# A change to a kernel

A Trainium2 kernel in Tile for eight cores. Each change is traced through the code before it is run; then its result is given, and at the end why.

## The inputs

From the reference program:

~~~python
kernel_name = 'mk_flamingo_gated_d1_seqx_r4_e72141'
~~~

The reference program's inputs, by name, type and shape, before any split over the cores:

~~~text
x: bfloat16 [8, 512, 256]
ctx_512: bfloat16 [8, 1601, 128]
g_xattn: bfloat16 [1]
g_ffn: bfloat16 [1]
L0_xattn_Wk: bfloat16 [256, 256]
L0_xattn_bk: bfloat16 [256]
L0_xattn_Wq: bfloat16 [256, 256]
L0_xattn_bq: bfloat16 [256]
L0_xattn_Wv: bfloat16 [256, 256]
L0_xattn_bv: bfloat16 [256]
L0_xattn_Wck: bfloat16 [128, 256]
L0_xattn_bck: bfloat16 [256]
L0_xattn_Wcq: bfloat16 [256, 256]
L0_xattn_bcq: bfloat16 [256]
L0_xattn_Wcv: bfloat16 [128, 256]
L0_xattn_bcv: bfloat16 [256]
L0_xattn_Wp: bfloat16 [256, 256]
L0_xattn_bp: bfloat16 [256]
L0_ffn_router_W: bfloat16 [2, 256, 6]
L0_ffn_router_b: bfloat16 [2, 6]
L0_ffn_gate_bias: bfloat16 [2, 6]
L0_ffn_exp_Wup: bfloat16 [6, 256, 256]
L0_ffn_exp_bup: bfloat16 [6, 256]
L0_ffn_exp_Wg: bfloat16 [6, 256, 256]
L0_ffn_exp_bg: bfloat16 [6, 256]
L0_ffn_exp_Wdown: bfloat16 [6, 256, 256]
L0_ffn_exp_bdown: bfloat16 [6, 256]
L0_ffn_share_Wup: bfloat16 [256, 512]
L0_ffn_share_bup: bfloat16 [512]
L0_ffn_share_Wg: bfloat16 [256, 256]
L0_ffn_share_bg: bfloat16 [256]
L0_ffn_share_Wdown: bfloat16 [256, 256]
L0_ffn_share_bdown: bfloat16 [256]
L0_ffn_norm_w: bfloat16 [2, 256]
~~~

## The kernel

This version passes the check below. Parts that the changes do not touch are left out, as marked.

~~~python
import concourse.bass as bass
from concourse import mybir
BF = mybir.dt.bfloat16
F32 = mybir.dt.float32
I32 = mybir.dt.int32
H16 = mybir.dt.float16
F32R = mybir.dt.float32r
AF = mybir.ActivationFunctionType
OP = mybir.AluOpType
AX = mybir.AxisListType
PSUM = bass.MemoryType.PSUM
T = 512
NK = 1601
NKT = 13
SAFE2 = (60.0 / 0.25) ** 2
H = 16
E = 6
# ... lines 18 to 20 left out
def kernel(tc, ins, outs):
    nc = tc.nc
    out = outs[0]
    ctxs = []
    def pool(**kw):
        c = tc.tile_pool(**kw)
        p = c.__enter__()
        ctxs.append(c)
        return p
    cst = pool(name="cst", bufs=1)
    wrk = pool(name="wrk", bufs=2)
    pp = pool(name="pp", bufs=5)
    ps_s = pool(name="ps_s", bufs=2, space=PSUM)
    ps_a = pool(name="ps_a", bufs=1, space=PSUM)
    ps_m = pool(name="ps_m", bufs=2, space=PSUM)
    def mm_tile(shape, dt=F32):
        return ps_m.tile(shape, dt, name="mm", tag="mm")
    ident = cst.tile([128, 128], BF, name="ident")
    nc.gpsimd.memset(ident[:], 0.0)
    nc.gpsimd.affine_select(out=ident[:], in_=ident[:], compare_op=OP.not_equal, fill=1.0, base=0,
                            pattern=[[-1, 128]], channel_multiplier=1)
    rows1 = cst.tile([8, 128], BF, name="rows1")
# ... lines 43 to 84 stand in the diff
    ld(out=rows2[0:12, :], in_=ins["L0_ffn_exp_bup"][:, :].rearrange("e (c p) -> (e c) p", p=128))
    ld(out=rows2[12:24, :], in_=ins["L0_ffn_exp_bg"][:, :].rearrange("e (c p) -> (e c) p", p=128))
    ld(out=rows2[24:28, :], in_=ins["L0_ffn_share_bup"][:].rearrange("(c p) -> c p", p=128))
    ld(out=rows2[28:30, :], in_=ins["L0_ffn_share_bg"][:].rearrange("(c p) -> c p", p=128))
    ld(out=rows2[30:32, :], in_=ins["L0_xattn_bv"][:].rearrange("(c p) -> c p", p=128))
    ld(out=rows2[32:34, :], in_=ins["L0_xattn_bcv"][:].rearrange("(c p) -> c p", p=128))
    bprow = cst.tile([1, 256], BF, name="bprow")
    ld(out=bprow[:], in_=ins["L0_xattn_bp"][:].unsqueeze(0))
    bdn = cst.tile([8, 256], BF, name="bdn")
    ld(out=bdn[0:6, :], in_=ins["L0_ffn_exp_bdown"][:, :])
    ld(out=bdn[6:7, :], in_=ins["L0_ffn_share_bdown"][:].unsqueeze(0))
    ld(out=bdn[7:8, :], in_=ins["L0_ffn_share_bdown"][:].unsqueeze(0))
    gts = cst.tile([128, 2], BF, name="gts")
    ld(out=gts[:, 0:1], in_=ins["g_xattn"][:].partition_broadcast(128))
    ld(out=gts[:, 1:2], in_=ins["g_ffn"][:].partition_broadcast(128))
    rbb = cst.tile([128, 2, 2, 6], BF, name="rbb")
    ld(out=rbb[:, :, 0, :], in_=ins["L0_ffn_router_b"][:, :].partition_broadcast(128))
    ld(out=rbb[:, :, 1, :], in_=ins["L0_ffn_gate_bias"][:, :].partition_broadcast(128))
    nwb = cst.tile([128, 2, 256], BF, name="nwb")
    ld(out=nwb[:], in_=ins["L0_ffn_norm_w"][:, :].partition_broadcast(128))
    rw = cst.tile([128, 2, 2, 6], BF, name="rw")
    ld(out=rw[:], in_=ins["L0_ffn_router_W"][:, :, :].rearrange("j (c p) e -> p j c e", p=128))
    pt = mm_tile([128, 16], BF)
    nc.tensor.transpose(pt[:, 0:8], rows1[:], ident[0:8, 0:8])
    bqk = cst.tile([128, 8], F32, name="bqk")
    nc.vector.tensor_copy(bqk[:], pt[:, 0:8])
    def rsqrt(dst, src, n, tag):
        hb = wrk.tile([128, n], F32, name="rs_h", tag="rs_h" + tag)
        nc.vector.tensor_scalar(hb[:], src, -0.5, None, op0=OP.mult)
        i = wrk.tile([128, n], I32, name="rs_i", tag="rs_i" + tag)
# ... lines 115 to 125 stand in the diff
        n = len(srcs)
        mv = wrk.tile([128, n, 2], F32, name="ln_mv", tag="ln_mv" + tag)
        for i in range(n):
            st = wrk.tile([128, 6], F32, name="ln_st", tag="ln_st")
            nc.vector.bn_stats(st[:], srcs[i])
            nc.vector.bn_aggr(mv[:, i, :], st[:])
        ve = wrk.tile([128, n], F32, name="ln_ve", tag="ln_ve" + tag)
        nc.vector.tensor_scalar(ve[:], mv[:, :, 1], 1e-5, None, op0=OP.add)
        r = wrk.tile([128, n], F32, name="ln_r", tag="ln_r" + tag)
        rsqrt(r[:], ve[:], n, tag)
# ... lines 136 to 155 stand in the diff
        nc.scalar.activation(dst, src, AF.Identity, bias=bqk[:, col:col + 1])
    qz = {k: [cst.tile([128, 2, 8, 256], H16, name=f"qz{k}{G}") for G in range(2)] for k in "sc"}
    kT = {"s": [cst.tile([128, T], H16, name=f"kT{G}") for G in range(2)],
          "c": [cst.tile([128, NKT * 128], H16, name=f"ckT{G}") for G in range(2)]}
    for G in range(2):
        nc.gpsimd.memset(kT["c"][G][:, NK:], 0.0)
    vS = cst.tile([128, 4, H, 17], H16, name="vS")
# ... lines 163 to 202 stand in the diff
                nc.tensor.matmul(p[:, u, :], xnT[:, c, 128 * (t + u):128 * (t + u) + 128], wv[:, c, :],
                                 start=(c == 0), stop=(c == 1))
        nc.vector.tensor_copy(vS[:, t:t + 2, :, 0:16], p[:].rearrange("p t (h d) -> p t h d", d=16))
    def proj_vc(t):
        m = min(2, NKT - t)
        p = mm_tile([128, 2, 256])
# ... lines 209 to 305 stand in the diff
        blocks = [("c", kt, q0, W) for kt in range(NKT)]
# ... lines 307 to 357 stand in the diff
            m = wrk.tile([128, 32], F32, name="mx", tag="mx", bufs=1)
            for h in range(16):
                G = h // 8
                lq = {k: qz[k][G][:, qt // 2, h % 8, 128 * (qt % 2):128 * (qt % 2) + 128] for k in "sc"}
                n = 128 * qt + 128
# ... lines 363 to 369 stand in the diff
                nc.vector.tensor_reduce(m[:, h:h + 1], st[:, 0:n], op=OP.max, axis=AX.X)
                mc = wrk.tile([128, 4], F32, name="mxc", tag="mxc")
                for q in range(4):
                    nq = 512 if q < 3 else NK - 1536
                    if q % 2 == 0:
                        sc = ps_s.tile([128, 4, 256], F32, name="sc", tag="sc")
                        s1 = sc[:].rearrange("p a b -> p (a b)")
                    o = 512 * (q % 2)
                    nc.tensor.matmul(s1[:, o:o + nq], lq["c"], kT["c"][G][:, 512 * q:512 * q + nq], start=True, stop=True)
                    nc.vector.tensor_reduce(mc[:, q:q + 1], s1[:, o:o + nq], op=OP.max, axis=AX.X)
                nc.vector.tensor_reduce(m[:, 16 + h:17 + h], mc[:], op=OP.max, axis=AX.X)
            mb = wrk.tile([128, 32], BF, name="mxb", tag="mxb", bufs=1)
            nc.vector.tensor_scalar(mb[:], m[:], -1.0, None, op0=OP.mult)
            pm = mm_tile([32, 128], BF)
            nc.tensor.transpose(pm[:], mb[:], ident[:])
            nc.vector.tensor_copy(mT[:, 128 * qt:128 * qt + 128], pm[:])
        return mT
    def attn_post(q0, y, res):
        W, nt = 256, 2
        yT = wrk.tile([128, 2, W], H16, name="yT", tag="yT")
        pty = mm_tile([128, 2, W], H16)
        for u in range(nt):
            for c in range(2):
                nc.tensor.transpose(pty[:, c, 128 * u:128 * u + 128], y[:, u, 128 * c:128 * c + 128], identh[:])
        nc.vector.tensor_copy(yT[:], pty[:])
        x1 = wrk.tile([128, nt, 256], F32, name="x1", tag="x1")
        for u in range(nt):
            po = mm_tile([128, 256])
            for c in range(2):
                nc.tensor.matmul(po[:], yT[:, c, 128 * u:128 * u + 128], wp[:, c, :], start=(c == 0), stop=False)
            nc.tensor.matmul(po[:], ones_r[:], brow[:], start=False, stop=True)
            nc.vector.scalar_tensor_tensor(x1[:, u, :], po[:], tg[:, 0:1], x_sb[:, q0 // 128 + u, :],
                                           op0=OP.mult, op1=OP.add)
        xf = wrk.tile([128, nt, 256], F32, name="xf", tag="xf")
        layernorm([xf[:, u, :] for u in range(nt)], [x1[:, u, :] for u in range(nt)], "b")
        res.append((x1, xf))
    def to_T(xf, W):
        nt = W // 128
        xfT = wrk.tile([128, 2, W], F32, name="xfT", tag="xfT", bufs=1)
        xfR = wrk.tile([128, 2, W], F32R, name="xfR", tag="xfR", bufs=1)
        ptx = mm_tile([128, 2, W])
        for u in range(nt):
            for c in range(2):
                nc.tensor.transpose(ptx[:, c, 128 * u:128 * u + 128], xf[:, u, 128 * c:128 * c + 128], identf[:])
        nc.vector.tensor_copy(xfR[:], ptx[:])
        nc.scalar.copy(xfT[:], ptx[:])
        return xfT, xfR
    def ffn(x1, xf, q0, W, ob, tail):
        nt = W // 128
        for j in range(2):
            xfT, xfR = to_T(xf, W)
            pg = mm_tile([128, nt, 8])
            for u in range(nt):
                for c in range(2):
                    nc.tensor.matmul(pg[:, u, 0:6], xfT[:, c, 128 * u:128 * u + 128], rwf[:, j, c, :],
                                     start=(c == 0), stop=(c == 1))
            yield
            gb = wrk.tile([128, nt, 2, 8], F32, name="gb", tag="gb")
            nc.vector.memset(gb[:, :, :, 6:8], -1e30)
            nc.vector.tensor_tensor(gb[:, :, 0, 0:6], pg[:, :, 0:6],
                                    rbb[:, j, 0, :].unsqueeze(1).to_broadcast([128, nt, 6]), op=OP.add)
            nc.vector.tensor_tensor(gb[:, :, 1, 0:6], gb[:, :, 0, 0:6],
                                    rbb[:, j, 1, :].unsqueeze(1).to_broadcast([128, nt, 6]), op=OP.add)
# ... lines 433 to 436 left out
            wb = wrk.tile([128, nt, 8], H16, name="wb", tag="wb")
            for u in range(nt):
                nc.vector.max(m8[:, u, :], gb[:, u, 1, :])
                nc.vector.tensor_scalar(selw[:, u, :], gb[:, u, 1, 0:6], m8[:, u, 1:2], 0.5, op0=OP.is_ge, op1=OP.mult)
            nc.vector.tensor_tensor(gm[:], selw[:], gb[:, :, 0, 0:6], op=OP.mult)
            nc.vector.tensor_reduce(sm[:], gm[:], op=OP.add, axis=AX.X)
            nc.vector.tensor_tensor(gm[:], gb[:, :, 0, 0:6], sm[:].unsqueeze(2).to_broadcast([128, nt, 6]), op=OP.subtract)
            nc.scalar.activation(gm[:], gm[:], AF.Tanh)
            nc.vector.scalar_tensor_tensor(wb[:, :, 0:6], gm[:], 1.0, selw[:], op0=OP.add, op1=OP.mult)
            nc.vector.memset(wb[:, :, 6:8], 1.0)
            ptw = mm_tile([8, W], H16)
            for u in range(nt):
                nc.tensor.transpose(ptw[:, 128 * u:128 * u + 128], wb[:, u, :], identh[:])
            wT = wrk.tile([8, W], H16, name="wT", tag="wT")
            nc.vector.tensor_copy(wT[:], ptw[:])
            yield
            wB = wrk.tile([128, E, W], F32, name="wB", tag="wB", bufs=1)
            for e in range(0, E, 2):
                pw = mm_tile([128, 2, W])
                for u in range(2):
                    nc.tensor.matmul(pw[:, u, :], sel[:, e + u, :], wT[:], start=True, stop=True)
                if tail:
                    nc.scalar.copy(wB[:, e:e + 2, :], pw[:])
                else:
                    nc.vector.tensor_scalar(wB[:, e:e + 2, :], pw[:], 0.5, None, op0=OP.mult)
            yield
            z = ps_a.tile([128, nt, 256], F32, name="z", tag="z")
            nc.tensor.matmul(z[:].rearrange("p a b -> p (a b)"), zrow[:, 0:128], zrow[:, 0:nt * 256],
                             start=True, stop=False, skip_group_check=True)
            for u in range(nt):
                nc.tensor.matmul(z[:, u, :], wT[:, 128 * u:128 * u + 128], bdn[:], start=False, stop=False,
# ... lines 468 to 476 stand in the diff
                        lambda ic: (swd if tail else swdh)[:, ic, :], 24 + 2 * q, 28)
            def stage_up(e):
                up, gw, dn, bu, bg = wsel(e)
                if tail:
                    sct = ps_s.tile([128, 4, 256], F32, name="sc", tag="sc")
                    ph = sct[:, 0:2, :]
                    pgt = sct[:, 2:4, :]
                else:
                    ph = mm_tile([128, 2, W])[:]
                    pgt = None
                for ic in range(2):
                    for hc in range(2):
                        nc.tensor.matmul(ph[:, ic, :], up(hc, ic), xfR[:, hc, :], start=(hc == 0), stop=(hc == 1))
# ... lines 490 to 514 stand in the diff
                                                       hb[:, jc, :].bitcast(F32), op0=OP.add, op1=OP.mult)
                    if e < E:
                        nc.gpsimd.tensor_tensor(gh[:], gh[:], wbe, op=OP.mult)
                    nc.vector.scalar_tensor_tensor(av[:], sg[:], 1.0, gh[:], op0=OP.add, op1=OP.mult)
                return av
            def stage_down(e, av):
                up, gw, dn, bu, bg = wsel(e)
                for u in range(nt):
                    for ic in range(2):
                        nc.tensor.matmul(z[:, u, :], av[:, ic, 128 * u:128 * u + 128], dn(ic), start=False,
                                         stop=False, skip_group_check=True)
            order = [6, 7, 0, 1, 2, 3, 4, 5]
            hbs, avs = {}, {}
            for i in range(len(order) + 2):
                if i < 8:
                    hbs[i] = stage_up(order[i])
                    yield
                if 1 <= i < 9:
                    avs[i - 1] = stage_gate(order[i - 1], *hbs.pop(i - 1))
                    yield
# ... lines 535 to 541 stand in the diff
                st = wrk.tile([128, 6], F32, name="rm_st", tag="rm_st")
                nc.vector.bn_stats(st[:], yz[:, u, :])
                nc.vector.bn_aggr(mv[:, u, :], st[:])
            ms = wrk.tile([128, nt], F32, name="ms", tag="ms")
            nc.vector.tensor_tensor(ms[:], mv[:, :, 0], mv[:, :, 0], op=OP.mult)
            nc.vector.scalar_tensor_tensor(ms[:], ms[:], 1e-6, mv[:, :, 1], op0=OP.add, op1=OP.add)
            r = wrk.tile([128, nt], F32, name="rm_r", tag="rm_r")
            rsqrt(r[:], ms[:], nt, "c")
            xf = wrk.tile([128, nt, 256], F32, name="xf2", tag=f"xf2{j}", bufs=1)
            for u in range(nt):
                nc.vector.scalar_tensor_tensor(xf[:, u, :], yz[:, u, :], r[:, u:u + 1], nwb[:, j, :],
                                               op0=OP.mult, op1=OP.mult)
        for u in range(nt):
            nc.vector.scalar_tensor_tensor(ob[:, 256 * u:256 * u + 256], xf[:, u, :], tg[:, 1:2], x1[:, u, :],
                                           op0=OP.mult, op1=OP.add)
    def gather(ob, slot, q0, W):
        nt = W // 128
        ev = every[:, slot, :, 0:nt * 256]
        with tc.collective(replica_groups=[list(range(8))], shared_outs=[ev], sems=1) as cc:
            (recv,) = cc.sems
            cc.remote_dma_broadcast_einops(ev, ob[:], remote_sem=recv, repeat="R p f -> S p R f")
            cc.wait_inc(recv, 16, acquire=[ev])
        for b in range(8):
            nc.sync.dma_start(out=out[b, q0:q0 + W, :].rearrange("(u p) c -> p u c", p=128),
                              in_=ev[:, b, :].rearrange("p (u c) -> p u c", c=256))
    def weave(main, fill, ratio):
        credit = 0.0
        alive = True
        for _ in main:
            credit += ratio
            while alive and credit >= 1.0:
                credit -= 1.0
                try:
                    next(fill)
                except StopIteration:
                    alive = False
        if alive:
            for _ in fill:
                pass
    def chain(*gs):
        for g in gs:
            yield from g
# ... lines 584 to 592 stand in the diff
        for _ in attention(1, ysB, mT):
            pass
    attn_post(0, y0, r)
    obs = [cst.tile([128, 512], BF, name=f"ob{i}") for i in range(2)]
    weave(attention(1, y1), ffn(r[0][0], r[0][1], 0, 256, obs[0], False), 0.85)
    gather(obs[0], 0, 0, 256)
    nc.vector.copy_predicated(y1[:], flag_m[:].unsqueeze(2).to_broadcast([128, 2, 256]), ysB[:])
    attn_post(256, y1, r)
    for _ in ffn(r[1][0], r[1][1], 256, 256, obs[1], True):
        pass
    gather(obs[1], 0, 256, 256)
    for c in reversed(ctxs):
        c.__exit__(None, None, None)
~~~

## The check

Each version is built for the chip and then run in the instruction-level simulator with its race detector on. The run must end, and the outputs must be finite and agree with the reference within bounds. A version can fail by a data race, a semaphore race, a deadlock, NaN or inf, wrong values, a read of memory that it has not written, or a refusal by the build. The simulator fills memory that was never written with NaN and refuses most reads of bytes that still belong to an earlier tile. Tile gives a tile its slot at its first write; tiles of one tag take their slots in the order in which the code first writes them, while other ready work may be reordered; a deadlock over slots is found when the kernel is built.

## Change 1, to the kernel above

~~~diff
--- before.py
+++ after.py
@@ -43,42 +43,42 @@
     ctx_sb = cst.tile([128, NKT, 128], BF, name="ctx_sb")
     nc.vector.memset(ctx_sb[:, 12, :], 0.0)
     identh = cst.tile([128, 128], H16, name="identh")
-    nc.vector.tensor_copy(identh[:], ident[:])
-    identf = cst.tile([128, 128], F32, name="identf")
-    nc.vector.tensor_copy(identf[:], ident[:])
+    nc.gpsimd.memset(identh[:], 0.0)
+    nc.gpsimd.affine_select(out=identh[:], in_=identh[:], compare_op=OP.not_equal, fill=1.0, base=0,
+                            pattern=[[-1, 128]], channel_multiplier=1)
     ones_r = cst.tile([1, 128], H16, name="ones_r")
     nc.vector.memset(ones_r[:], 1.0)
     zrow = cst.tile([1, 512], BF, name="zrow")
     nc.vector.memset(zrow[:], 0.0)
     blk = cst.tile([128, 8], F32, name="blk")
     nc.vector.tensor_reduce(blk[:], ident[:].rearrange("p (a b) -> p a b", b=16), op=OP.add, axis=AX.X)
-    blkb = cst.tile([128, 8], BF, name="blkb")
-    nc.vector.tensor_copy(blkb[:], blk[:])
+    blkw = cst.tile([128, 216], BF, name="blkw")
+    nc.gpsimd.memset(blkw[:], 0.0)
     ones32 = cst.tile([32, 128], BF, name="ones32")
     nc.vector.memset(ones32[:], 1.0)
     ysB = cst.tile([128, 2, 256], H16, name="ysB")
-    nc.gpsimd.memset(ysB[:], 0.0)
     x_sb = cst.tile([128, 4, 256], BF, name="x_sb")
     xv = ins["x"][0, :, :].rearrange("(t p) c -> p t c", p=128)
-    for t in range(0, 4, 2):
-        nc.sync.dma_start(out=x_sb[:, t:t + 2, :], in_=xv[:, t:t + 2, :])
+    nc.sync.dma_start(out=x_sb[:, 0:2, :], in_=xv[:, 0:2, :])
     cv = ins["ctx_512"][0, :, :]
     def load_w(name, rows=256, cols=256, eng=None):
         t = cst.tile([128, rows // 128, cols], BF, name="w_" + name)
         (eng or nc.sync).dma_start(out=t[:], in_=ins[name][:, :].rearrange("(c p) n -> p c n", p=128))
         return t
+    cvt = cv[0:1536, :].rearrange("(t p) c -> p t c", p=128)
+    nc.sync.dma_start(out=ctx_sb[:, 0:4, :], in_=cvt[:, 0:4, :])
+    wck = load_w("L0_xattn_Wck", rows=128, eng=nc.scalar)
+    wcq = load_w("L0_xattn_Wcq", eng=nc.scalar)
     for i, n in enumerate(("bq", "bcq", "bk", "bck")):
         nc.scalar.dma_start(out=rows1[2 * i:2 * i + 2, :], in_=ins["L0_xattn_" + n][:].rearrange("(g p) -> g p", g=2))
-    wck = load_w("L0_xattn_Wck", rows=128)
-    cvt = cv[0:1536, :].rearrange("(t p) c -> p t c", p=128)
-    for t in range(0, 12, 4):
+    wcv = load_w("L0_xattn_Wcv", rows=128)
+    for t in range(4, 12, 4):
         nc.sync.dma_start(out=ctx_sb[:, t:t + 4, :], in_=cvt[:, t:t + 4, :])
     nc.sync.dma_start(out=ctx_sb[0:65, 12, :], in_=cv[1536:1601, :])
-    wcq = load_w("L0_xattn_Wcq")
-    wcv = load_w("L0_xattn_Wcv", rows=128)
     wq = load_w("L0_xattn_Wq")
     wk = load_w("L0_xattn_Wk")
     wv = load_w("L0_xattn_Wv")
+    nc.sync.dma_start(out=x_sb[:, 2:4, :], in_=xv[:, 2:4, :])
     wp = load_w("L0_xattn_Wp")
     rows2 = cst.tile([34, 128], BF, name="rows2")
     ld = nc.sync.dma_start
@@ -115,11 +115,11 @@
         nc.vector.tensor_scalar(i[:], src.bitcast(I32), 1, None, op0=OP.logical_shift_right)
         nc.vector.tensor_scalar(i[:], i[:], -1.0, float(0x5F3759DF), op0=OP.mult, op1=OP.add)
         y = i[:].bitcast(F32)
-        for it in range(3):
+        for it in range(2):
             t = wrk.tile([128, n], F32, name="rs_t", tag="rs_t" + tag)
             nc.vector.tensor_tensor(t[:], y, y, op=OP.mult)
             nc.vector.tensor_tensor(t[:], t[:], hb[:], op=OP.mult)
-            o = dst if it == 2 else wrk.tile([128, n], F32, name="rs_y", tag="rs_y" + tag)[:]
+            o = dst if it == 1 else wrk.tile([128, n], F32, name="rs_y", tag="rs_y" + tag)[:]
             nc.vector.scalar_tensor_tensor(o, t[:], 1.5, y, op0=OP.add, op1=OP.mult)
             y = o
     def layernorm(dsts, srcs, tag):
@@ -136,20 +136,28 @@
         for i in range(n):
             nc.vector.tensor_scalar(dsts[i], srcs[i], mv[:, i, 0:1], r[:, i:i + 1], op0=OP.subtract, op1=OP.mult)
     xn = cst.tile([128, 4, 256], H16, name="xn")
-    layernorm([xn[:, t, :] for t in range(4)], [x_sb[:, t, :] for t in range(4)], "a")
     xnT = cst.tile([128, 2, T], H16, name="xnT")
-    for c in range(2):
-        ptx = mm_tile([128, T], H16)
-        for t in range(4):
-            nc.tensor.transpose(ptx[:, 128 * t:128 * t + 128], xn[:, t, 128 * c:128 * c + 128], identh[:])
-        nc.any.tensor_copy(xnT[:, c, :], ptx[:])
+    def ln_half(ch, eng):
+        ts = range(2 * ch, 2 * ch + 2)
+        layernorm([xn[:, t, :] for t in ts], [x_sb[:, t, :] for t in ts], "a")
+        ptx = mm_tile([128, 2, 256], H16)
+        for c in range(2):
+            for u, t in enumerate(ts):
+                nc.tensor.transpose(ptx[:, c, 128 * u:128 * u + 128], xn[:, t, 128 * c:128 * c + 128], identh[:])
+        eng(xnT[:, :, 256 * ch:256 * ch + 256], ptx[:])
     ctxT = cst.tile([128, NKT * 128], BF, name="ctxT")
-    for q in range(4):
+    def ctx_t(q, eng):
         n = 4 if q < 3 else 1
         ptx = mm_tile([128, 512], BF)
         for t in range(n):
             nc.tensor.transpose(ptx[:, 128 * t:128 * t + 128], ctx_sb[:, 4 * q + t, :], ident[:])
-        nc.any.tensor_copy(ctxT[:, 512 * q:512 * q + 128 * n], ptx[:, 0:128 * n])
+        eng(ctxT[:, 512 * q:512 * q + 128 * n], ptx[:, 0:128 * n])
+    ctx_t(0, nc.scalar.copy)
+    ln_half(0, nc.vector.tensor_copy)
+    identf = cst.tile([128, 128], F32, name="identf")
+    nc.gpsimd.tensor_copy(identf[:], identh[:])
+    nc.gpsimd.tensor_copy(blkw[:, 104:112], blk[:])
+    nc.gpsimd.memset(ysB[:], 0.0)
     def vec_bias(dst, src, col):
         nc.vector.tensor_scalar(dst, src, bqk[:, col:col + 1], None, op0=OP.add)
     def act_bias(dst, src, col):
@@ -163,40 +171,29 @@
     vC = cst.tile([128, NKT, H, 17], H16, name="vC")
     nc.gpsimd.memset(vS[:, :, :, 16], 1.0)
     nc.gpsimd.memset(vC[:, :, :, 16], 1.0)
-    qn = cst.tile([8, 2, 2], F32, name="qn")
-    kn = cst.tile([8, 2, 5], F32, name="kn")
-    def norms(src, dst):
-        n = src.shape[-1]
-        sq = wrk.tile([128, 512], BF, name="sq", tag="sq", bufs=1)
-        nc.gpsimd.tensor_tensor(sq[:, 0:n], src, src, op=OP.mult)
-        p = mm_tile([8, 512])
-        nc.tensor.matmul(p[:, 0:n], blkb[:], sq[:, 0:n], start=True, stop=True)
-        nc.vector.tensor_reduce(dst, p[:, 0:n], op=OP.max, axis=AX.X)
-    qraw = {}
-    def proj_q(kind, G, evac=None, heads=None):
+    qraw = {k: [cst.tile([128, T], H16, name=f"q{k}{G}") for G in range(2)] for k in "sc"}
+    def proj_x(w, G, ch, bi, dst, evac=None):
+        p = mm_tile([128, 256])
+        for c in range(2):
+            nc.tensor.matmul(p[:], w[:, c, 128 * G:128 * G + 128], xnT[:, c, 256 * ch:256 * ch + 256],
+                             start=(c == 0), stop=(c == 1))
+        (evac or vec_bias)(dst[:, 256 * ch:256 * ch + 256], p[:], bi + G)
+    def proj_q(kind, G, ch, evac=None):
         w, bi = (wq, 0) if kind == "s" else (wcq, 2)
-        if (kind, G) not in qraw:
-            p = mm_tile([128, T])
-            for c in range(2):
-                nc.tensor.matmul(p[:], w[:, c, 128 * G:128 * G + 128], xnT[:, c, :], start=(c == 0), stop=(c == 1))
-            t = cst.tile([128, T], H16, name=f"q{kind}{G}")
-            (evac or vec_bias)(t[:], p[:], bi + G)
-            qraw[(kind, G)] = t
-        t = qraw[(kind, G)]
-        for h in heads or range(8):
-            nc.vector.tensor_scalar(qz[kind][G][:, :, h, :], t[:].rearrange("p (c q) -> p c q", c=2),
+        proj_x(w, G, ch, bi, qraw[kind][G], evac)
+    def mask_q(kind, G, ch, heads):
+        for h in heads:
+            nc.vector.tensor_scalar(qz[kind][G][:, ch, h, :], qraw[kind][G][:, 256 * ch:256 * ch + 256],
                                     blk[:, h:h + 1], None, op0=OP.mult)
-    def proj_k(G, evac=None):
-        p = mm_tile([128, T])
-        for c in range(2):
-            nc.tensor.matmul(p[:], wk[:, c, 128 * G:128 * G + 128], xnT[:, c, :], start=(c == 0), stop=(c == 1))
-        (evac or vec_bias)(kT["s"][G][:], p[:], 4 + G)
+    def proj_k(G, ch, evac=None):
+        proj_x(wk, G, ch, 4, kT["s"][G], evac)
     def proj_ck(G, q, evac=None):
         n = 512 if q < 3 else NK - 1536
         p = mm_tile([128, 512])
         nc.tensor.matmul(p[:, 0:n], wck[:, 0, 128 * G:128 * G + 128], ctxT[:, 512 * q:512 * q + n], start=True, stop=True)
         (evac or vec_bias)(kT["c"][G][:, 512 * q:512 * q + n], p[:, 0:n], 6 + G)
-    def proj_vs(t):
+    def proj_vs(ch):
+        t = 2 * ch
         p = mm_tile([128, 2, 256])
         for u in range(2):
             for c in range(2):
@@ -209,97 +206,154 @@
         for u in range(m):
             nc.tensor.matmul(p[:, u, :], ctxT[:, 128 * (t + u):128 * (t + u) + 128], wcv[:, 0, :], start=True, stop=True)
         nc.vector.tensor_copy(vC[:, t:t + m, :, 0:16], p[:, 0:m, :].rearrange("p t (h d) -> p t h d", d=16))
-    def first_need(kind, kt):
-        if kind == "c":
+    def need_scores(kind, kt):
+        if kind == "c" and kt % 4 == 0:
             if kt == 0:
-                proj_q("c", 0, act_bias, range(4))
-            if kt % 4 == 0:
-                proj_ck(0, kt // 4, act_bias if kt == 0 else None)
-            if kt % 2 == 0:
-                proj_vc(kt)
-        elif kt == 0:
-            proj_q("s", 0, heads=range(4))
-            proj_k(0)
+                proj_q("c", 0, 0, act_bias)
+                mask_q("c", 0, 0, range(4))
+                proj_ck(0, 0, act_bias)
+                ctx_t(1, nc.vector.tensor_copy)
+            else:
+                if kt < 12:
+                    ctx_t(kt // 4 + 1, nc.vector.tensor_copy)
+                proj_ck(0, kt // 4)
+        elif kind == "s" and kt == 0:
+            proj_q("s", 0, 0)
+            mask_q("s", 0, 0, range(4))
+            proj_k(0, 0)
+    def need_pv(kind, kt):
+        if kind == "c" and kt % 2 == 0:
+            proj_vc(kt)
+        elif kind == "s" and kt == 0:
             proj_vs(0)
     flag_i = cst.tile([1, 1], I32, name="flag_i")
     flag_m = cst.tile([128, 1], I32, name="flag_m")
+    flag_v = []
     def phase_a_fill():
-        proj_q("c", 0, heads=range(4, 8))
-        yield
-        proj_q("s", 0, heads=range(4, 8))
-        yield
-        proj_q("c", 1)
-        yield
-        for q in range(4):
+        yield
+        yield
+        weight_loads()
+        mask_q("c", 0, 0, range(4, 8))
+        yield
+        proj_q("c", 1, 0)
+        mask_q("c", 1, 0, range(4))
+        yield
+        proj_ck(1, 0)
+        yield
+        mask_q("c", 1, 0, range(4, 8))
+        yield
+        for q in range(1, 4):
             proj_ck(1, q)
             yield
-        proj_q("s", 1)
-        yield
-        proj_k(1)
-        yield
-        proj_vs(2)
-        yield
+        proj_q("s", 1, 0)
+        mask_q("s", 1, 0, range(4))
+        yield
+        proj_k(1, 0)
+        mask_q("s", 1, 0, range(4, 8))
+        yield
+        ln_half(1, nc.vector.tensor_copy)
+        yield
+        mask_q("s", 0, 0, range(4, 8))
+        yield
+        for kind in "cs":
+            for G in range(2):
+                proj_q(kind, G, 1)
+                yield
         for G in range(2):
-            for ki, kind in enumerate("sc"):
-                norms(qraw[(kind, G)][:], qn[:, G, ki:ki + 1])
-                yield
-            norms(kT["s"][G][:], kn[:, G, 0:1])
+            proj_k(G, 1)
             yield
-            for q in range(4):
-                n = 512 if q < 3 else NK - 1536
-                norms(kT["c"][G][:, 512 * q:512 * q + n], kn[:, G, 1 + q:2 + q])
-                yield
-        km = wrk.tile([8, 2, 2], F32, name="km", tag="km", bufs=1)
-        nc.vector.tensor_copy(km[:, :, 0], kn[:, :, 0])
-        nc.vector.tensor_reduce(km[:, :, 1], kn[:, :, 1:5], op=OP.max, axis=AX.X)
-        nc.vector.tensor_tensor(km[:], km[:], qn[:], op=OP.mult)
-        bad = wrk.tile([8, 4], BF, name="bad", tag="bad", bufs=1)
-        nc.vector.tensor_scalar(bad[:], km[:].rearrange("p a b -> p (a b)"), SAFE2, None, op0=OP.is_le)
-        nc.vector.tensor_scalar(bad[:], bad[:], -1.0, 1.0, op0=OP.mult, op1=OP.add)
-        p = mm_tile([128, 4])
-        nc.tensor.matmul(p[:], ones32[0:8, :], bad[:], start=True, stop=True)
-        fs = wrk.tile([128, 1], F32, name="fs", tag="fs", bufs=1)
-        nc.vector.tensor_reduce(fs[:], p[:], op=OP.max, axis=AX.X)
-        nc.vector.tensor_scalar(fs[:], fs[:], 1.0, None, op0=OP.min)
-        nc.vector.tensor_copy(flag_m[:], fs[:])
-        nc.vector.tensor_copy(flag_i[:], fs[0:1, :])
-        yield
-    def load_r(name, cols=256):
-        t = cst.tile([128, 2, cols], F32R, name="w_" + name)
+        proj_vs(1)
+        yield
+        pieces = [qraw["s"][0][:], qraw["s"][1][:], qraw["c"][0][:], qraw["c"][1][:], kT["s"][0][:], kT["s"][1][:]]
+        for q in range(4):
+            n = 512 if q < 3 else NK - 1536
+            for G in range(2):
+                pieces.append(kT["c"][G][:, 512 * q:512 * q + n])
+        npc = len(pieces)
+        pn = ps_a.tile([8 * npc, 512], F32, name="pn", tag="z")
+        sqs = {}
+        masks = [(k, G, hs) for k in "cs" for G in range(2) for hs in (range(4), range(4, 8))]
+        for i in range(npc + 2):
+            if i < npc:
+                sq = wrk.tile([128, 512], BF, name="sq", tag="sq", bufs=3)
+                n = pieces[i].shape[-1]
+                nc.gpsimd.tensor_tensor(sq[:, 0:n], pieces[i], pieces[i], op=OP.mult)
+                sqs[i] = (sq, n)
+            if i < len(masks):
+                mask_q(masks[i][0], masks[i][1], 1, masks[i][2])
+            if i >= 2:
+                sq, n = sqs.pop(i - 2)
+                o = 8 * (i - 2)
+                nc.tensor.matmul(pn[:, 0:n], blkw[:, 104 - o:104 - o + 8 * npc], sq[:, 0:n], start=(i == 2),
+                                 stop=(i == npc + 1), skip_group_check=True)
+            yield
+        nm = wrk.tile([8 * npc, 1], F32, name="nm", tag="nm", bufs=1)
+        nc.vector.tensor_reduce(nm[:], pn[:], op=OP.max, axis=AX.X)
+        p = mm_tile([1, 8 * npc])
+        nc.tensor.matmul(p[:], nm[:], identf[0:8 * npc, 0:8 * npc], start=True, stop=True)
+        yield
+        row = wrk.tile([1, 14, 8], F32, name="nrow", tag="nrow", bufs=1)
+        nc.vector.tensor_copy(row[:, 0:npc, :].rearrange("p a b -> p (a b)"), p[:])
+        for i in (8, 10, 12):
+            nc.vector.tensor_tensor(row[:, 6:8, :], row[:, 6:8, :], row[:, i:i + 2, :], op=OP.max)
+        nc.vector.tensor_tensor(row[:, 0:4, :], row[:, 0:4, :], row[:, 4:8, :], op=OP.mult)
+        f1 = wrk.tile([1, 2], BF, name="f1", tag="f1", bufs=1)
+        f2 = wrk.tile([1, 1], F32, name="f2", tag="f2", bufs=1)
+        nc.vector.tensor_reduce(f2[:], row[:, 0:4, :], op=OP.max, axis=AX.XY)
+        nc.vector.tensor_scalar(f2[:], f2[:], SAFE2, None, op0=OP.is_le)
+        nc.vector.tensor_scalar(f1[:, 0:1], f2[:], -1.0, 1.0, op0=OP.mult, op1=OP.add)
+        nc.vector.tensor_copy(flag_i[:], f1[:, 0:1])
+        p = mm_tile([128, 1])
+        nc.tensor.matmul(p[:], ones32[0:1, :], f1[:, 0:1], start=True, stop=True)
+        nc.vector.tensor_copy(flag_m[:], p[:])
+        yield
+    bff = cst.tile([128, 34], F32, name="bff")
+    bfh = cst.tile([128, 34], F32, name="bfh")
+    brow = cst.tile([1, 256], H16, name="brow")
+    tg = cst.tile([128, 2], F32, name="tg")
+    rwf = cst.tile([128, 2, 2, 6], F32, name="rwf")
+    def ffn_prep():
+        pt = mm_tile([128, 64], BF)
+        nc.tensor.transpose(pt[:, 0:34], rows2[:], ident[0:34, 0:34])
+        nc.vector.tensor_copy(bff[:], pt[:, 0:34])
+        nc.vector.tensor_scalar(bfh[:], bff[:], 0.5, None, op0=OP.mult)
+        yield
+        bvs = cst.tile([128, 2], H16, name="bvs")
+        nc.vector.tensor_tensor(bvs[:], bff[:, 30:32], bff[:, 32:34], op=OP.add)
+        pb = mm_tile([1, 256])
+        for c in range(2):
+            nc.tensor.matmul(pb[:], bvs[:, c:c + 1], wp[:, c, :], start=(c == 0), stop=(c == 1))
+        nc.vector.tensor_tensor(brow[:], pb[:], bprow[:], op=OP.add)
+        yield
+        nc.scalar.activation(tg[:], gts[:], AF.Tanh)
+        nc.gpsimd.tensor_copy(rwf[:], rw[:])
+        yield
+    def tile_r(name, cols=256):
+        return cst.tile([128, 2, cols], F32R, name="w_" + name)
+    def load_r(t, name):
+        nc.gpsimd.tensor_copy(t[0:1, 0, 0:1], kT["c"][0][0:1, 512:513])
         nc.gpsimd.dma_start(out=t[:], in_=ins[name][:, :].rearrange("(c p) n -> p c n", p=128))
-        return t
-    swup = load_r("L0_ffn_share_Wup", cols=512)
-    swg = load_r("L0_ffn_share_Wg")
-    swd = load_r("L0_ffn_share_Wdown")
-    swdh = cst.tile([128, 2, 256], F32R, name="swdh")
-    nc.gpsimd.tensor_scalar(swdh[:], swd[:].bitcast(F32), 0.5, None, op0=OP.mult)
+    swup = tile_r("swup", 512)
+    swg = tile_r("swg")
+    swd = tile_r("swd")
+    swdh = tile_r("swdh")
     ew = {}
     for n in ("Wup", "Wg", "Wdown"):
-        ew[n] = cst.tile([128, E, 2, 256], F32R, name="e" + n)
-    for e in range(E):
-        for n in ("Wup", "Wg", "Wdown"):
-            nc.gpsimd.dma_start(out=ew[n][:, e, :, :], in_=ins["L0_ffn_exp_" + n][e, :, :].rearrange("(c p) n -> p c n", p=128))
+        ew[n] = [cst.tile([128, 2, 256], F32R, name=f"e{n}{e}") for e in range(E)]
     sel = cst.tile([8, 8, 128], H16, name="sel")
-    nc.gpsimd.memset(sel[:], 0.0)
-    nc.gpsimd.affine_select(out=sel[:], in_=sel[:], compare_op=OP.not_equal, fill=1.0, base=0,
-                            pattern=[[-1, 8], [0, 128]], channel_multiplier=1)
-    rwf = cst.tile([128, 2, 2, 6], F32, name="rwf")
-    nc.gpsimd.tensor_copy(rwf[:], rw[:])
-    pt = mm_tile([128, 64], BF)
-    nc.tensor.transpose(pt[:, 0:34], rows2[:], ident[0:34, 0:34])
-    bff = cst.tile([128, 34], F32, name="bff")
-    nc.vector.tensor_copy(bff[:], pt[:, 0:34])
-    bfh = cst.tile([128, 34], F32, name="bfh")
-    nc.vector.tensor_scalar(bfh[:], bff[:], 0.5, None, op0=OP.mult)
-    bvs = cst.tile([128, 2], H16, name="bvs")
-    nc.vector.tensor_tensor(bvs[:], bff[:, 30:32], bff[:, 32:34], op=OP.add)
-    pb = mm_tile([1, 256])
-    for c in range(2):
-        nc.tensor.matmul(pb[:], bvs[:, c:c + 1], wp[:, c, :], start=(c == 0), stop=(c == 1))
-    brow = cst.tile([1, 256], H16, name="brow")
-    nc.vector.tensor_tensor(brow[:], pb[:], bprow[:], op=OP.add)
-    tg = cst.tile([128, 2], F32, name="tg")
-    nc.scalar.activation(tg[:], gts[:], AF.Tanh)
+    def weight_loads():
+        load_r(swup, "L0_ffn_share_Wup")
+        load_r(swg, "L0_ffn_share_Wg")
+        load_r(swd, "L0_ffn_share_Wdown")
+        nc.gpsimd.tensor_scalar(swdh[:], swd[:].bitcast(F32), 0.5, None, op0=OP.mult)
+        for e in range(E):
+            for n in ("Wup", "Wg", "Wdown"):
+                t = ew[n][e]
+                nc.gpsimd.tensor_copy(t[0:1, 0, 0:1], kT["c"][0][0:1, 512:513])
+                nc.gpsimd.dma_start(out=t[:], in_=ins["L0_ffn_exp_" + n][e, :, :].rearrange("(c p) n -> p c n", p=128))
+        nc.gpsimd.memset(sel[:], 0.0)
+        nc.gpsimd.affine_select(out=sel[:], in_=sel[:], compare_op=OP.not_equal, fill=1.0, base=0,
+                                pattern=[[-1, 8], [0, 128]], channel_multiplier=1)
     every = cst.tile([128, 1, 8, 512], BF, name="every")
     def attention(ch, y, mT=None, first=False):
         q0, W, nt = 256 * ch, 256, 2
@@ -307,51 +361,73 @@
         for kt in range((q0 + W) // 128):
             qs = max(q0, kt * 128)
             blocks.append(("s", kt, qs, q0 + W - qs))
-        for g in range(4):
+        items = [(g, *b) for g in range(4) for b in blocks]
+        scs, accs = {}, {}
+        def scores(i):
+            g, kind, kt, qs, w = items[i]
+            if first and g == 0:
+                need_scores(kind, kt)
             G, hb = g // 2, 4 * (g % 2)
-            acc = ps_a.tile([128, nt, 2, 4, 17], F32, name="acc", tag="acc")
-            ncol = nt * 2 * 4 * 17
-            nc.tensor.matmul(acc[:].rearrange("p a b c d -> p (a b c d)"), zrow[:, 0:128], zrow[:, 0:ncol],
-                             start=True, stop=False, skip_group_check=True)
-            for kind, kt, qs, w in blocks:
-                if first and g == 0:
-                    first_need(kind, kt)
-                sc = ps_s.tile([128, 4, 256], F32, name="sc", tag="sc")
-                kk = kT[kind][G][:, 128 * kt:128 * kt + 128]
-                qq = qz[kind][G][:, ch, :, qs - q0:qs - q0 + w]
-                if mT is None:
-                    for j in range(0, 4, 2):
-                        nc.tensor.matmul(sc[:, j:j + 2, 0:w], kk, qq[:, hb + j:hb + j + 2, :], start=True, stop=True)
-                else:
-                    for j in range(4):
-                        r = 16 * (kind == "c") + 4 * g + j
-                        mrow = wrk.tile([32, 256], BF, name="mrow", tag="mrow")
-                        nc.vector.tensor_scalar(mrow[:, 0:w], mT[:, qs:qs + w], identf[0:32, r:r + 1], None, op0=OP.mult)
-                        nc.tensor.matmul(sc[:, j, 0:w], kk, qq[:, hb + j, :], start=True, stop=False)
-                        nc.tensor.matmul(sc[:, j, 0:w], ones32[:], mrow[:, 0:w], start=False, stop=True)
-                p = pp.tile([128, 4, 256], BF, name="p", tag="p")
-                nc.scalar.activation(p[:, :, 0:w], sc[:, :, 0:w], AF.Exp, scale=0.25)
-                if kind == "s" and kt * 128 >= q0:
-                    nc.gpsimd.affine_select(out=p[:, :, 0:128], in_=p[:, :, 0:128],
-                                            pattern=[[0, 4], [1, 128]], base=0, channel_multiplier=-1,
-                                            compare_op=OP.is_ge, fill=0.0)
-                rows = 65 if (kind == "c" and kt == 12) else 128
-                v = vS if kind == "s" else vC
+            sc = ps_s.tile([128, 4, 256], F32, name="sc", tag="sc")
+            kk = kT[kind][G][:, 128 * kt:128 * kt + 128]
+            qq = qz[kind][G][:, ch, :, qs - q0:qs - q0 + w]
+            if mT is None:
+                for j in range(0, 4, 2):
+                    nc.tensor.matmul(sc[:, j:j + 2, 0:w], kk, qq[:, hb + j:hb + j + 2, :], start=True, stop=True)
+            else:
                 for j in range(4):
-                    for u in range(w // 128):
-                        qt = (qs - q0) // 128 + u
-                        nc.tensor.matmul(acc[:, qt, 0 if kind == "s" else 1, j, :],
-                                         p[0:rows, j, 128 * u:128 * u + 128],
-                                         v[0:rows, kt, 4 * g + j, :],
-                                         start=False, stop=False, skip_group_check=True)
-                yield
-            rc = wrk.tile([128, nt * 8], F32, name="rc", tag="rc")
-            af = acc[:].rearrange("p a b c d -> p (a b c) d")
-            nc.vector.reciprocal(rc[:], af[:, :, 16])
-            ym = wrk.tile([128, nt, 2, 64], F32, name="ym", tag="ym")
-            nc.vector.tensor_tensor(ym[:].rearrange("p a b (c d) -> p (a b c) d", d=16), af[:, :, 0:16],
-                                    rc[:].unsqueeze(2).to_broadcast([128, nt * 8, 16]), op=OP.mult)
-            nc.gpsimd.tensor_tensor(y[:, :, 64 * g:64 * g + 64], ym[:, :, 0, :], ym[:, :, 1, :], op=OP.add)
+                    r = 16 * (kind == "c") + 4 * g + j
+                    mrow = wrk.tile([32, 256], BF, name="mrow", tag="mrow")
+                    nc.vector.tensor_scalar(mrow[:, 0:w], mT[:, qs:qs + w], identf[0:32, r:r + 1], None, op0=OP.mult)
+                    nc.tensor.matmul(sc[:, j, 0:w], kk, qq[:, hb + j, :], start=True, stop=False)
+                    nc.tensor.matmul(sc[:, j, 0:w], ones32[:], mrow[:, 0:w], start=False, stop=True)
+            scs[i] = sc
+        def exps(i):
+            g, kind, kt, qs, w = items[i]
+            sc = scs.pop(i)
+            p = pp.tile([128, 4, 256], BF, name="p", tag="p")
+            nc.scalar.activation(p[:, :, 0:w], sc[:, :, 0:w], AF.Exp, scale=0.25)
+            if kind == "s" and kt * 128 >= q0:
+                nc.gpsimd.affine_select(out=p[:, :, 0:128], in_=p[:, :, 0:128],
+                                        pattern=[[0, 4], [1, 128]], base=0, channel_multiplier=-1,
+                                        compare_op=OP.is_ge, fill=0.0)
+            return p
+        def pv(i, p):
+            g, kind, kt, qs, w = items[i]
+            if first and g == 0:
+                need_pv(kind, kt)
+            if i % len(blocks) == 0:
+                acc = ps_a.tile([128, nt, 2, 4, 17], F32, name="acc", tag="acc")
+                ncol = nt * 2 * 4 * 17
+                nc.tensor.matmul(acc[:].rearrange("p a b c d -> p (a b c d)"), zrow[:, 0:128], zrow[:, 0:ncol],
+                                 start=True, stop=False, skip_group_check=True)
+                accs[g] = acc
+            acc = accs[g]
+            rows = 65 if (kind == "c" and kt == 12) else 128
+            v = vS if kind == "s" else vC
+            for j in range(4):
+                for u in range(w // 128):
+                    qt = (qs - q0) // 128 + u
+                    nc.tensor.matmul(acc[:, qt, 0 if kind == "s" else 1, j, :],
+                                     p[0:rows, j, 128 * u:128 * u + 128],
+                                     v[0:rows, kt, 4 * g + j, :],
+                                     start=False, stop=False, skip_group_check=True)
+            if i % len(blocks) == len(blocks) - 1:
+                rc = wrk.tile([128, nt * 8], F32, name="rc", tag="rc")
+                af = acc[:].rearrange("p a b c d -> p (a b c) d")
+                nc.vector.reciprocal(rc[:], af[:, :, 16])
+                ym = wrk.tile([128, nt, 2, 64], F32, name="ym", tag="ym")
+                nc.vector.tensor_tensor(ym[:].rearrange("p a b (c d) -> p (a b c) d", d=16), af[:, :, 0:16],
+                                        rc[:].unsqueeze(2).to_broadcast([128, nt * 8, 16]), op=OP.mult)
+                nc.gpsimd.tensor_tensor(y[:, :, 64 * g:64 * g + 64], ym[:, :, 0, :], ym[:, :, 1, :], op=OP.add)
+        scores(0)
+        scores(1)
+        for i in range(len(items)):
+            p = exps(i)
+            if i + 2 < len(items):
+                scores(i + 2)
+            pv(i, p)
+            yield
     def row_max():
         mT = cst.tile([32, T], BF, name="mT")
         for qt in range(4):
@@ -363,7 +439,7 @@
                 sc = ps_s.tile([128, 4, 256], F32, name="sc", tag="sc")
                 s1 = sc[:].rearrange("p a b -> p (a b)")
                 nc.tensor.matmul(s1[:, 0:n], lq["s"], kT["s"][G][:, 0:n], start=True, stop=True)
-                st = wrk.tile([128, 512], F32, name="mst", tag="yz")
+                st = wrk.tile([128, 512], F32, name="mst", tag="yz", bufs=1)
                 nc.vector.tensor_copy(st[:, 0:n], s1[:, 0:n])
                 nc.gpsimd.affine_select(out=st[:, n - 128:n], in_=st[:, n - 128:n], pattern=[[-1, 128]], base=0,
                                         channel_multiplier=1, compare_op=OP.is_ge, fill=-3.0e38)
@@ -468,9 +544,9 @@
                                  skip_group_check=True)
             def wsel(e):
                 if e < E:
-                    return (lambda hc, ic: ew["Wup"][:, e, hc, 128 * ic:128 * ic + 128],
-                            lambda ic, jc: ew["Wg"][:, e, ic, 128 * jc:128 * jc + 128],
-                            lambda ic: ew["Wdown"][:, e, ic, :], 2 * e, 12 + 2 * e)
+                    return (lambda hc, ic: ew["Wup"][e][:, hc, 128 * ic:128 * ic + 128],
+                            lambda ic, jc: ew["Wg"][e][:, ic, 128 * jc:128 * jc + 128],
+                            lambda ic: ew["Wdown"][e][:, ic, :], 2 * e, 12 + 2 * e)
                 q = e - E
                 return (lambda hc, ic: swup[:, hc, 256 * q + 128 * ic:256 * q + 128 * ic + 128],
                         lambda ic, jc: swg[:, ic, 128 * jc:128 * jc + 128],
@@ -490,25 +566,28 @@
                 hb = wrk.tile([128, 2, W], F32R, name="hb", tag="hb", bufs=3)
                 for ic in range(2):
                     nc.vector.tensor_scalar(hb[:, ic, :], ph[:, ic, :], bff[:, bu + ic:bu + ic + 1], None, op0=OP.add)
-                return hb, pgt
-            def stage_gate(e, hb, pgt):
+                hw = None
+                if tail and e < E:
+                    hw = wrk.tile([128, 2, W], F32, name="gh", tag="gh", bufs=2)
+                    nc.gpsimd.tensor_tensor(hw[:], hb[:].bitcast(F32), wB[:, e, :].unsqueeze(1).to_broadcast([128, 2, W]),
+                                            op=OP.mult)
+                return hb, pgt, hw
+            def stage_gate(e, hb, pgt, hw):
                 up, gw, dn, bu, bg = wsel(e)
                 if pgt is None:
                     pgt = mm_tile([128, 2, W])[:]
                 for jc in range(2):
                     for ic in range(2):
                         nc.tensor.matmul(pgt[:, jc, :], gw(ic, jc), hb[:, ic, :], start=(ic == 0), stop=(ic == 1))
-                sg = wrk.tile([128, 2, W], F32, name="sg", tag="sg", bufs=3)
+                sg = wrk.tile([128, 2, W], F32, name="sg", tag="sg", bufs=2)
                 av = wrk.tile([128, 2, W], F32R, name="av", tag="av", bufs=3)
                 wbe = wB[:, e, :].unsqueeze(1).to_broadcast([128, 2, W]) if e < E else None
                 if tail:
                     for jc in range(2):
                         nc.scalar.activation(sg[:, jc, :], pgt[:, jc, :], AF.Silu, bias=bff[:, bg + jc:bg + jc + 1])
-                    if e < E:
-                        nc.gpsimd.tensor_tensor(sg[:], sg[:], wbe, op=OP.mult)
-                    nc.vector.tensor_tensor(av[:], sg[:], hb[:].bitcast(F32), op=OP.mult)
+                    nc.vector.tensor_tensor(av[:], sg[:], hw[:] if e < E else hb[:].bitcast(F32), op=OP.mult)
                 else:
-                    gh = wrk.tile([128, 2, W], F32, name="gh", tag="gh", bufs=1)
+                    gh = wrk.tile([128, 2, W], F32, name="gh", tag="gh", bufs=2)
                     for jc in range(2):
                         nc.scalar.activation(sg[:, jc, :], pgt[:, jc, :], AF.Tanh, bias=bfh[:, bg + jc:bg + jc + 1], scale=0.5)
                         nc.vector.scalar_tensor_tensor(gh[:, jc, :], pgt[:, jc, :], bff[:, bg + jc:bg + jc + 1],
@@ -535,7 +614,7 @@
                 if i >= 2:
                     stage_down(order[i - 2], avs.pop(i - 2))
                     yield
-            yz = wrk.tile([128, nt, 256], F32, name="yz", tag="yz")
+            yz = wrk.tile([128, nt, 256], F32, name="yz", tag="yz", bufs=1)
             nc.vector.tensor_tensor(yz[:], z[:], xf[:], op=OP.add)
             mv = wrk.tile([128, nt, 2], F32, name="rm_mv", tag="rm_mv")
             for u in range(nt):
@@ -584,9 +663,10 @@
     r = []
     y0 = cst.tile([128, 2, 256], H16, name="y0")
     y1 = cst.tile([128, 2, 256], H16, name="y1")
-    weave(attention(0, y0, first=True), phase_a_fill(), 0.7)
+    weave(attention(0, y0, first=True), chain(phase_a_fill(), ffn_prep()), 0.75)
     fl = nc.values_load(flag_i[0:1, 0:1], min_val=0, max_val=1)
-    with tc.If(fl > 0):
+    tc.mark_branch_hint_location("safe")
+    with tc.If(fl > 0, label="safe", preferred_fallthrough_block=False):
         mT = row_max()
         for _ in attention(0, y0, mT):
             pass
~~~

### Trace

1. Hunks in order.
 - Constants: `identh` by `affine_select`; `identf` moved; `blkb` becomes `blkw` [128,216]; DMA order changed.
 - `rsqrt`: two Newton steps.
 - `ln_half` and `ctx_t` replace whole-sequence versions.
 - Projections split by `ch`; `norms` goes; `need_scores`/`need_pv` replace `first_need`.
 - `phase_a_fill` rewritten; `pn` in tag `z`; `sq` has 3 slots.
 - `ffn_prep` and `weight_loads` deferred; `ew` split per expert.
 - `attention` pipelined: scores run two items ahead.
 - `yz` 1 slot, `sg` 2, `gh` 2; tail weighting moves into `stage_up`.
 - `tc.If` gains a label and a hint.

2. Constants. `identh` is zeroed, then filled on the diagonal, before `ln_half(0)` transposes with it. `identf` is copied from `identh` on GpSimd, SBUF to SBUF, before its readers (the norm matmul, `to_T`, the masked rows). `blkw` is zeroed, then columns 104:112 take `blk`. `ysB` is zeroed before the branch writes it. `wck`, `wcq` and `rows1` are plain loads on the scalar queue.

3. Does the shorter `rsqrt` lose accuracy? Iteration 0 writes `rs_y` and iteration 1 writes `dst`, as `it == 1` says. The magic seed is about 3.4% off; Newton gives about 0.18%, then about 5e-6. That is far below bf16 rounding.

4. Half layernorm. `ln_half(0)` fills `xnT[:, :, 0:256]`; phase-0 projections read exactly 256*ch with ch=0, and `proj_vs(0)` reads 0:256. The second half is read only by ch=1 calls. They follow `ln_half(1)` in the generator.

5. Does lookahead read anything before it is written? With ch=0 there are 13+2=15 blocks and 60 items. `scores(0)` runs `proj_q`, the mask of heads 0-3, `proj_ck(0,0)` and `ctx_t(1)`. At kt=4 `ctx_t(2)` and `proj_ck(0,1)` run, at kt=8 `ctx_t(3)` and `proj_ck(0,2)`, at kt=12 `proj_ck(0,3)`. `pv` of an even kt calls `proj_vc`, whose ctxT chunk is already there; kt=12 takes m=1.

6. Fill timing at 0.75: the nexts made after y main yields are floor(0.75y). Next 3 runs `weight_loads` and masks c heads 4-7. It comes at y=4.
 - Its gate reads `kT["c"][0][0:1, 512:513]`, written by `proj_ck(0,1)` in `scores(4)`, which is traced at i=2, so before y=4.
 - Group 1 needs those masks at `scores(15)`, traced at i=13: in time.
 - Group 1's s block is item 28, traced at i=26 after 26 yields, or 19 nexts; `mask_q("s", 0, 0, range(4, 8))` is next 13.
 - Group 2 starts with `scores(30)` at i=28 (21 nexts); its G=1 work is nexts 4 to 11.
 - `proj_ck(1,1..3)` are nexts 7 to 9, at y=10 to 12; `ctx_t(3)` was traced at i=6.
 All producers precede readers in code order.

7. Norm matrix. There are 6+8=14 pieces, so `pn` is [112,512] F32, 2 KiB, one bank. For o=0 the weights are columns 104:216, so `blk` lands on rows 0:8; at a middle piece, o=56, columns 48:160 put it on rows 56:64; for o=104 columns 0:112 put it on rows 104:112. Piece 0 is 512 wide with `start`, so every column of all 112 rows is written; later matmuls add zeros to other rows. The last pieces have n=65 and read only what was squared. The Trainium skill's PSUM page says a matmul without `first_mm` accumulates where the bit is set, and the first matmul set it everywhere here.

8. `sq` slots: iteration i writes sq(i), and sq(i-3) was consumed by the matmul at iteration i-1. Three slots suffice. `pn` shares the one slot of `z`, but `ffn` starts after the fill is drained.

9. Flag arithmetic. `nm` [112,1] times the identity gives [1,112] in F32. Rows 6:8 take the maximum with 8:10, 10:12, 12:14, the ck pieces by G. Then entries 0:4 (qs0, qs1, qc0, qc1) multiply 4:8 (ks0, ks1, kc0, kc1). The maximum against SAFE2, inverted, gives 1 when unsafe, the old sense. `f1[:, 1]` is never written and never read.

10. Do slots deadlock? `scores(2)` follows `exps(0)`, so two `sc` slots suffice. `acc` is taken in `pv` at the group's first item, after the previous group's `reciprocal` and multiply. The `mm` tile held across a yield at next 37 is alone, because group 0's projections are long over. Fill totals 41 steps against 45 credits, and `weave` drains anyway.

11. Space. PSUM: `ps_s` 4 banks, `ps_a` 2 (acc, z/pn), `ps_m` 2: eight, full but fitting.
 SBUF is near the limit, so in bytes with 32-byte rounding. `cst`: constants, inputs and small weights to `bqk` 18336; xn, xnT, ctxT 7424; qz 32768; kT 8704; vS, vC 9248; qraw 4096; flags, biases, rwf 1056; shared weights 10240; ew 36864; sel 2048; every 8192; mT, y, ob 5120; total 144096.
 `wrk` large tags: sq 3072, yz 2048, mrow 1024, rc and ym 2176, yT 2048, x1 and xf 8192, xfT and xfR 4096, wB 6144, wT 1024, hb 6144, sg 4096, av 6144, gh 4096, xf2 4096; total 54400. `pp` 10240.
 Sum 208736 of about 208 KiB. Small tags (rsqrt 768, layernorm and rms about 700, router about 800, maxima and flag about 800) come to about 3.1 KB, leaving roughly 1 KB. Four router lines are left out, so the router figure is approximate. Against the earlier version, sq +2048, gh +2048, yz -2048, sg -2048, and blkw plus the flag row under 1 KB. It fits narrowly.

12. Deferred weights. The tiny `tensor_copy` writes t[0:1,0,0:1], then the DMA overwrites all of t; both go through the tile, so Tile orders them. The casting DMA stays on GpSimd, as the Trainium skill's DMA page requires. `swdh` is made after `swd` arrives. `brow`, `tg`, `rwf`, `bff` are written by `ffn_prep` before `attn_post(0, ...)`.

13. Tail FFN. `hw` = hb × wB, and av = silu × hw: the same product, reordered. Iteration i writes hw(i) before gate i-1 reads hw(i-1): two live, `gh` has two. hw(i+1) follows gate(i-1). `stage_gate` takes the three-element tuple. For experts 6 and 7 `hb` is used. `sg` is released by its `av`.

14. `tc.If(..., label="safe", preferred_fallthrough_block=False)` leaves the condition `fl > 0` unchanged. The marked location has the same label; whether the builder objects cannot be settled from the printed lines.

15. Weighing: no read precedes its write, no tag needs more slots than it has, the flag keeps its sense. The riskiest new access is the gate read of column 512 of `kT["c"][0]`, closed by `proj_ck(0, kt // 4)` traced in `scores(4)` before next 3. Narrow SBUF space and the branch arguments are the remaining doubts. The version is expected to pass.

Verdict before the run: it passes the check (chance of passing: 82 in 100).

### Result

The version passed the check.

## Why change 1 passed

A near version read memory that it had not written, or went out of bounds:

~~~text
concourse.bass_interp.WorkerFailure: Worker process crashed during simulation: 2 (exit code 1), 3 (exit code 1), 6 (exit code 1), 7 (exit code 1), 8 (exit code 1)
Worker 2 raised RuntimeError: Attempt to read data for sbuf tensor qs0_247 (id: 56) accessed memory that's uninitialized
(The other workers' errors are in this exception's `raised`, and on stderr.)
~~~

From that version to this one:

~~~diff
--- before.py
+++ after.py
@@ -231,8 +231,8 @@
     flag_v = []
     def phase_a_fill():
+        yield
+        yield
+        weight_loads()
         mask_q("c", 0, 0, range(4, 8))
-        yield
-        proj_q("s", 0, 0) if False else None
-        mask_q("s", 0, 0, range(4, 8))
         yield
         proj_q("c", 1, 0)
@@ -253,4 +253,6 @@
         yield
         ln_half(1, nc.vector.tensor_copy)
+        yield
+        mask_q("s", 0, 0, range(4, 8))
         yield
         for kind in "cs":
@@ -330,5 +332,5 @@
         return cst.tile([128, 2, cols], F32R, name="w_" + name)
     def load_r(t, name):
-        nc.gpsimd.tensor_copy(t[0:1, 0, 0:1], kT["c"][0][0:1, 0:1])
+        nc.gpsimd.tensor_copy(t[0:1, 0, 0:1], kT["c"][0][0:1, 512:513])
         nc.gpsimd.dma_start(out=t[:], in_=ins[name][:, :].rearrange("(c p) n -> p c n", p=128))
     swup = tile_r("swup", 512)
@@ -348,5 +350,5 @@
             for n in ("Wup", "Wg", "Wdown"):
                 t = ew[n][e]
-                nc.gpsimd.tensor_copy(t[0:1, 0, 0:1], kT["c"][0][0:1, 0:1])
+                nc.gpsimd.tensor_copy(t[0:1, 0, 0:1], kT["c"][0][0:1, 512:513])
                 nc.gpsimd.dma_start(out=t[:], in_=ins["L0_ffn_exp_" + n][e, :, :].rearrange("(c p) n -> p c n", p=128))
         nc.gpsimd.memset(sel[:], 0.0)
@@ -662,5 +664,4 @@
     y0 = cst.tile([128, 2, 256], H16, name="y0")
     y1 = cst.tile([128, 2, 256], H16, name="y1")
-    weight_loads()
     weave(attention(0, y0, first=True), chain(phase_a_fill(), ffn_prep()), 0.75)
     fl = nc.values_load(flag_i[0:1, 0:1], min_val=0, max_val=1)
~~~

The place most likely to break is `mask_q("s", 0, 0, range(4, 8))` in `phase_a_fill`. It reads `qraw["s"][0]`, the tile named `qs0`, and does not call the projection itself. Columns 0:256 are written by `proj_q("s", 0, 0)`, which `need_scores` calls for item 13. `scores(13)` is traced at i=11, so the write is traced before the twelfth yield of `attention`.

The mask is now fill step 13. At ratio 0.75 that step runs after yield 18, since 0.75×17 is 12.75. The masked heads are first used in group 1's s block, item 28, traced at i=26. The mask therefore falls between its writer and its reader.

In the near version the mask sat after the first `yield`, beside the inert `proj_q("s", 0, 0) if False else None`. That is fill step 2, run after yield 3, when only `scores(0)` to `scores(4)` had been traced. Nothing had written `qs0`, which matches "sbuf tensor qs0_247 ... accessed memory that's uninitialized".

The rule comes from the code and the message: Tile orders a read only behind writes traced before it, and the simulator refuses most reads of unwritten bytes. The move of `weight_loads()` and of the gate column does not touch `qs0`. It removes a second unwritten read, which the printed message does not name: called before `weave`, the gate read column 0 of `kT["c"][0]`, which only `proj_ck(0, 0)` writes, traced in `scores(0)`.

On a chip. No chip run of this version is shown, and a pass in the simulator leaves that open.

The trace in hindsight. The forecast was right. Step 6 decided it: it counted floor(0.75y), put this mask at next 13 and its reader `scores(28)` at i=26. Both recount correctly, as do the 14 pieces, 41 fill steps against 45 credits, and 208736 bytes. 

Step 6 closes with all producers preceding readers, yet never places the mask's own input, `proj_q("s", 0, 0)` at i=11; that is the edge whose break the message reports. Step 15 names the gate column as the riskiest access; the near version read its gate too early as well, but the printed message does not report it. The router figure in step 11 rested on left-out lines, and step 14 left the builder's view of the label open. The pass settles that the space fits and that the build accepts the branch arguments.

To carry over. When filler work is woven by a ratio into a loop that produces data lazily, count for each filler step both the yield at which its input is first traced and the item that first reads its output.
